# A change to a kernel

A Trainium2 kernel in raw Bass. Each change is traced through the code before it is run; then its result is given, and at the end why.

## The inputs

The reference program's inputs, by name, type and shape:

~~~text
x: float32 [1250, 768]
src: int32 [20000]
dst: int32 [20000]
edge_type_3: int32 [20000]
L0_gnn_W: float32 [768, 768]
L0_gnn_b: float32 [768]
L1_gnn_W1: float32 [3, 768, 768]
L1_gnn_q1: float32 [768, 4]
L1_gnn_k1: float32 [768, 4]
L1_gnn_b1: float32 [768]
L1_gnn_W2: float32 [3, 768, 768]
L1_gnn_q2: float32 [768, 1]
L1_gnn_k2: float32 [768, 1]
L1_gnn_b2: float32 [768]
~~~

## The kernel

This version passes the check below. Parts that the changes do not touch are left out, as marked.

~~~python
from contextlib import ExitStack
import concourse.bass as bass
from concourse import mybir
ALU = mybir.AluOpType
ACT = mybir.ActivationFunctionType
AX = mybir.AxisListType
F32 = mybir.dt.float32
BF16 = mybir.dt.bfloat16
F16 = mybir.dt.float16
I32 = mybir.dt.int32
ds = bass.ds
P = 128
N = 1250
E = 20000
D = 768
R = 3
NT = (N + P - 1) // P
NP_ = NT * P
KT = D // P
LAST = N - (NT - 1) * P
EP, EC = 125, 160
assert EP * EC == E
PAIR = 2 * P
MAXPAIRS = (E + NT * (PAIR - 1)) // PAIR
PAIRS_STEP = 3
NPAIR = R * NT * PAIRS_STEP
assert NPAIR >= MAXPAIRS + 2
T = 2 * NPAIR
HALF = D // 2
RING = 3
ROW = D + 4
ROUND = 12582912.0
NEG = -1.5e38
EPS_LN = 1e-5
EPS_Z = 1e-16
SLOPE = 0.2
def gnn_kernel(nc, x, src, dst, edge_type, W0, b0, W1, q1, k1, b1, W2, q2, k2, b2, out, debug=None):
    HEADS = {1: 4, 2: 1}
# ... lines 39 to 42 left out
    WIDTH = {0: D + 1, 1: D + HEADS[1], 2: D + HEADS[2]}
    rows = {l: nc.dram_tensor(f"rows{l}", [NP_ if l == 0 else R * NP_, WIDTH[l]], F32).ap() for l in (0, 1, 2)}
    keys = {l: nc.dram_tensor(f"keys{l}", [R * NP_, HEADS[l]], F32).ap() for l in (1, 2)}
    with ExitStack() as ctx:
        def sb(name, shape, dt=F32):
            return ctx.enter_context(nc.sbuf_tensor(name, shape, dt))
        def sem(name):
            return ctx.enter_context(nc.semaphore(name))
        ps = ctx.enter_context(nc.psum_tensor("ps", [P, 8, 512], F32))
        psf = ps[:, :, :].rearrange("p b c -> p (b c)")
        xs = sb("xs", [P, NT, D])
        hT = sb("hT", [P, KT, NP_])
        wreg = sb("wreg", [P, 2, KT, D])
        hw0 = wreg[:, :, :, :].rearrange("p a k d -> p (a k d)")[:, 0:NT * D].rearrange("p (t d) -> p t d", t=NT)
        stT = sb("stT", [P, T * P], BF16)
# ... lines 58 to 62 left out
        zw = sb("zw", [P, 2, 2, 4, P])
        negm = hn[:, 0, 0:4 * P].rearrange("p (a b c) -> p a b c", a=2, b=2)
        s16 = sb("s16", [P, 2, P], BF16)
        bias = sb("bias", [P, D])
        etmp = sb("etmp", [P, D])
        mtm = etmp[:, 0:NPAIR * 4]
        qv = etmp[:, NPAIR * 4:NPAIR * 4 + NT * 2 * R * 4].rearrange("p (t q) -> p t q", t=NT)
        stf = stT[:, :].bitcast(F32)
        at = [0]
        def temp(words, dt=F32, parts=P):
            v = stf[0:parts, at[0]:at[0] + words]
            at[0] += words
            assert at[0] <= T * P // 2
            return v if dt == F32 else v.bitcast(dt)
# ... lines 77 to 93 left out
        PB = 4
# ... lines 95 to 98 left out
        iota_f = sb("iota_f", [P, T])
        iota_h = sb("iota_h", [P, T], F16)
        iota_p = sb("iota_p", [P, 1])
        ident = sb("ident", [P, P])
        ident16 = sb("ident16", [P, P], BF16)
        zero16 = sb("zero16", [P, HALF + 2], BF16)
# ... lines 105 to 107 left out
        al = sb("al", [P, T * 4])
        fields = al[:, 0:2 * T].rearrange("p (f c) -> p f c", f=2)
        t_r = al[:, 2 * T:3 * T]
        t_s = al[:, 3 * T:4 * T]
        tl = sb("tl", [P, T])
        idx0 = sb("idx0", [P, T], I32)
        idxr = sb("idxr", [P, T], I32)
        idxs = sb("idxs", [P, 2 * RING], I32)
        kidx = sb("kidx", [P, 2, 2 * PAIRS_STEP], I32)
        rmask = sb("rmask", [P, T, R])
        pj = sb("pj", [P, NT, NPAIR])
        tot = sb("tot", [P, NT])
        cnt = sb("cnt", [P, NT])
        pstart = sb("pstart", [P, 2, NT + 6])
# ... lines 122 to 130 left out
        q16 = sb("q16", [P, NT, 3, R * 4], BF16)
        m16 = sb("m16", [P, NT, 3, 4], BF16)
        mx = sb("mx", [P, NT, 4])
        mxr = sb("mxr", [P, NT, 4])
        kb = sb("kb", [P, 2, 2 * PAIRS_STEP, 4])
        qs = sb("qs", [P, T * 4])
        me = qs
        atmp = sb("atmp", [P, 2 * PAIRS_STEP * 4])
        mt = sb("mt", [P, NPAIR * 4])
        z = sb("z", [P, 4])
        rz = sb("rz", [P, 4])
        qe = ringf[:, 0:T * R * 4]
# ... lines 143 to 149 left out
        pool_c = sem("pool_c")
# ... lines 151 to 157 left out
        slots_ready = sem("slots_ready")
# ... lines 159 to 161 left out
        p_ready = sem("p_ready")
        hw_ready = sem("hw_ready")
        dve_c = sem("dve_c")
# ... lines 165 to 170 left out
        turn = sem("turn")
# ... lines 172 to 175 left out
        s_w = {l: sem(f"s_w{l}") for l in (1, 2)}
        s_wb = {l: [sem(f"s_wb{l}_{i}") for i in range(2)] for l in (1, 2)}
        stage_in = {l: sem(f"stage_in{l}") for l in (1, 2)}
# ... lines 179 to 182 left out
        qe_done = {l: sem(f"qe_done{l}") for l in (1, 2)}
        qe_read = {l: sem(f"qe_read{l}") for l in (1, 2)}
        qs_ready = sem("qs_ready")
        k_in = {l: [sem(f"k_in{l}_{i}") for i in range(2)] for l in (1, 2)}
        k_used = {l: sem(f"k_used{l}") for l in (1, 2)}
        k_ix = sem("k_ix")
        al_step = {l: sem(f"al_step{l}") for l in (1, 2)}
        nm_step = {l: sem(f"nm_step{l}") for l in (1, 2)}
        z_in = {l: sem(f"z_in{l}") for l in (1, 2)}
        z_done = {l: sem(f"z_done{l}") for l in (1, 2)}
        z_read = {l: sem(f"z_read{l}") for l in (1, 2)}
        m16_ready = sem("m16_ready")
        me_done = {l: sem(f"me_done{l}") for l in (1, 2)}
        me_read = {l: sem(f"me_read{l}") for l in (1, 2)}
# ... lines 197 to 202 left out
        NW = 2 * R * KT
        tbank = [2 * (n % 2) for n in range(NW + NT)] + [4 + 2 * (n % 2) for n in range(2 * NT)]
        def tbuf(n):
            return psf[:, tbank[n] * 512:tbank[n] * 512 + D]
        def load_bounds(eng):
            eng.wait_ge(bounds_ready, 1)
            return [0] + [eng.value_load(bounds[0:1, j:j + 1], min_val=j, max_val=MAXPAIRS) for j in range(1, NT + 1)]
# ... lines 210 to 242 left out
            def relay(l):
                sp.sem_inc(g_in[l], 1)
                with sp.Fori(0, groups) as g:
                    for s in range(2 * RING):
                        sp.wait_ge(g_sem[l][s], 16 * (g + 1))
                        sp.sem_inc(g_in[l], 1)
            relay(0)
            def load_weights(l, r):
                sp.dma_start(wreg[:, r % 2, :, :], Wd[l][r].rearrange("(k p) n -> p k n", p=P)).then_inc(s_wb[l][r % 2], 16)
# ... lines 252 to 294 left out
        def _(pool):
            nc.gpsimd.iota(iota_f[:, :], [[1, T]], base=0, channel_multiplier=0, allow_small_or_imprecise_dtypes=True).then_inc(pool_c, 1)
            nc.gpsimd.iota(iota_h[:, :], [[1, T]], base=0, channel_multiplier=0, allow_small_or_imprecise_dtypes=True).then_inc(pool_c, 1)
            nc.gpsimd.iota(iota_p[:, :], [[0, 1]], base=0, channel_multiplier=1, allow_small_or_imprecise_dtypes=True).then_inc(pool_c, 1)
            nc.gpsimd.memset(half[:, :], -0.5).then_inc(pool_c, 1)
            nc.gpsimd.memset(zero16[:, :], 0.0).then_inc(pool_c, 1)
            nc.gpsimd.memset(ones[:, :], 1.0).then_inc(pool_c, 1)
            pool.wait_ge(pool_c, 6)
            pool.wait_ge(var_ready, 1)
            nc.gpsimd.tensor_tensor(rstd[:, :], vare[:, :], half[:, :], ALU.pow).then_inc(rstd_ready, 1)
            pool.wait_ge(deg_ready, 1)
            nc.gpsimd.tensor_tensor(dinv[:, :], deg[:, :], half[:, :], ALU.pow).then_inc(dinv_ready, 1)
            bnd = load_bounds(pool)
            groups = (bnd[NT] + (RING - 1)) // RING
            def gather_rows(l, idx, ix0):
                with pool.Fori(0, groups) as g:
                    pool.wait_ge(g_in[l], 2 * RING * g + 1)
                    nc.gpsimd.tensor_copy(idxs[:, :], idx[:, ds(g * (2 * RING), 2 * RING)]).then_inc(ix, 1)
                    pool.wait_ge(ix, g + (ix0 + 1))
                    pool.sem_inc(turn, 1)
                    for s in range(2 * RING):
                        if s % 2 == 0:
                            pool.wait_ge(w_used[l], g * (2 * RING) + (s + 2))
                            pool.sem_inc(turn, 1)
                        nc.gpsimd.indirect_dma_start(ring[:, s, 0:WIDTH[l]], None, rows[l], bass.IndirectOffsetOnAxis(idxs[:, s:s + 1], 0)).then_inc(g_sem[l][s], 16)
            pool.wait_ge(slots_ready, 1)
            pool.wait_ge(s_rows0, 16 * (NT + 1))
            gather_rows(0, idx0, 0)
            pool.wait_ge(var_ready, 2)
            nc.gpsimd.tensor_tensor(rstd[:, :], vare[:, :], half[:, :], ALU.pow).then_inc(rstd_ready, 1)
            ix_count = groups
            for l in (1, 2):
                pool.wait_ge(s_keys, 16 * R * l)
                pool.sem_inc(k_used[l], 2)
                with pool.Fori(0, R * NT // 2) as g:
                    for hf in range(2):
                        pool.wait_ge(k_used[l], 2 * g + (hf + 1))
                        nc.gpsimd.tensor_copy(kidx[:, hf, :], idxr[:, ds((2 * g + hf) * (2 * PAIRS_STEP), 2 * PAIRS_STEP)]).then_inc(k_ix, 1)
                        pool.wait_ge(k_ix, 2 * g + (hf + 1 + (l - 1) * R * NT))
                        pool.sem_inc(turn, 1)
                        for s in range(2 * PAIRS_STEP):
                            nc.gpsimd.indirect_dma_start(kb[:, hf, s, 0:HEADS[l]], None, keys[l], bass.IndirectOffsetOnAxis(kidx[:, hf, s:s + 1], 0)).then_inc(k_in[l][hf], 16)
                for hf in range(2):
                    pool.wait_ge(stage_out[l][hf], 16 * R * NT // 2)
                pool.wait_ge(rows_go[l], 1)
                gather_rows(l, idxr, ix_count)
                ix_count = ix_count + groups
        @block.scalar
        def _(act):
            def copy_t(n, out_ap, func=ACT.Copy):
                act.wait_ge(t_ready, n + 1)
                return nc.scalar.activation(out_ap, tbuf(n), func)
# ... lines 347 to 350 left out
            for l in (1, 2):
                act.wait_ge(wt_used, l * R * KT)
                nc.scalar.activation(wqk[l][:, :, :, :],
                                     ps[:, 3 + l, 0:KT * 2 * R * HEADS[l]].rearrange("p (k a q) -> p k a q", k=KT, a=2), ACT.Copy).then_inc(wq_copied, 1)
# ... lines 355 to 368 left out
            for l in (1, 2):
                H = HEADS[l]
# ... lines 371 to 389 left out
                if l == 1:
                    for j in range(NT):
                        act.wait_ge(elu_in, j + 1)
                        nc.scalar.activation(etmp[:, :], etmp[:, :], ACT.Exp).then_inc(elu_exp, 1)
                        if j >= 1:
                            copy_t(NW + 2 * NT + j - 1, hT[:, :, (j - 1) * P:j * P]).then_inc(t_free, 1)
                    copy_t(NW + 3 * NT - 1, hT[:, :, (NT - 1) * P:NT * P]).then_inc(t_free, 1)
        @block.vector
        def _(dve):
            chain = [0]
            def link(ins):
                chain[0] += 1
                ins.then_inc(dve_c, 1)
                dve.wait_ge(dve_c, chain[0])
            V = nc.vector
            V.memset(xs[96:P, NT - 1, :], 0.0).then_inc(xpad, 1)
            dve.wait_ge(pool_c, 6)
            V.tensor_scalar(ident[:, :], iota_f[:, 0:P], iota_p[:, 0:1], None, ALU.is_equal).then_inc(consts, 1)
            V.tensor_scalar(ident16[:, :], iota_f[:, 0:P], iota_p[:, 0:1], None, ALU.is_equal).then_inc(consts, 1)
            V.tensor_scalar(upper[:, :], iota_f[0:EP, 0:P], iota_p[0:EP, 0:1], None, ALU.is_gt).then_inc(consts, 1)
            V.memset(stage[:, :, :], 1.0).then_inc(consts, 1)
            dve.wait_ge(s_edges, 48)
# ... lines 412 to 436 left out
            while s < NT:
                V.tensor_copy(pstart[:, 1 - u, 1:s + 1], pstart[:, u, 1:s + 1])
                link(V.tensor_tensor(pstart[:, 1 - u, s + 1:NT + 1], pstart[:, u, s + 1:NT + 1], pstart[:, u, 1:NT + 1 - s], ALU.add))
                u, s = 1 - u, 2 * s
            V.tensor_copy(bounds[:, :], pstart[:, u, 0:NT + 1]).then_inc(bounds_ready, 1)
            link(V.scalar_tensor_tensor(base[:, :], pstart[:, u, 0:NT], float(PAIR), ps[:, 7, 0:NT], ALU.mult, ALU.add))
            link(V.tensor_scalar(base[:, :], base[:, :], -1.0, None, ALU.add))
# ... lines 444 to 448 left out
            link(V.tensor_scalar(slot_hi, t_b, -ROUND, None, ALU.add))
            link(V.scalar_tensor_tensor(slot_lo, slot_hi, -float(P), t_a, ALU.mult, ALU.add))
            dve.wait_ge(ranks_out, 1)
            for j in range(NT):
                link(V.tensor_scalar(pj[:, j, :], iota_f[:, 0:NPAIR], pstart[:, u, j:j + 1], NEG, ALU.is_lt, ALU.mult))
                link(V.tensor_scalar(mtm[:, 0:NPAIR], iota_f[:, 0:NPAIR], pstart[:, u, j + 1:j + 2], NEG, ALU.is_ge, ALU.mult))
                link(V.tensor_tensor(pj[:, j, :], pj[:, j, :], mtm[:, 0:NPAIR], ALU.add))
            def moments(j):
                V.bn_stats(stats[:, 0, :], xs[:, j, 0:HALF])
                link(V.bn_stats(stats[:, 1, :], xs[:, j, HALF:D]))
                link(V.bn_aggr(mv[:, j, :], stats[:, :, :].rearrange("p a c -> p (a c)")))
# ... lines 460 to 466 left out
            dve.wait_ge(rstd_ready, 1)
            def edge_columns(c0):
                for b in range(PB):
                    dve.wait_ge(perm_free, c0 + (b + 1))
                    V.tensor_scalar(oh_lo[:, b, :], iota_h[0:EP, 0:P], slot_lo[:, ds(c0 + b, 1)], None, ALU.is_equal)
                    V.tensor_scalar(oh_tg[:, b, :], iota_h[0:EP, 0:P], dloc[:, ds(c0 + b, 1)], None, ALU.is_equal)
                    V.tensor_scalar(oh_hi[:, b, 0, :], iota_h[0:EP, :], slot_hi[:, ds(c0 + b, 1)], field1[:, ds(c0 + b, 1)], ALU.is_equal, ALU.mult)
                    V.tensor_scalar(oh_hi[:, b, 1, :], iota_h[0:EP, :], slot_hi[:, ds(c0 + b, 1)], field2[:, ds(c0 + b, 1)], ALU.is_equal, ALU.mult).then_inc(perm_in, 1)
# ... lines 475 to 490 left out
            for r in range(R):
                V.tensor_scalar(rmask[:, :, r], t_r[:, :], float(r), None, ALU.is_equal)
            link(V.scalar_tensor_tensor(t_s[:, :], t_r[:, :], float(NP_), t_s[:, :], ALU.mult, ALU.add))
            V.tensor_copy(idxr[:, :], t_s[:, :]).then_inc(slots_ready, 1)
            dve.wait_ge(slots_ready, 1)
            bnd = load_bounds(dve)
            groups = (bnd[NT] + (RING - 1)) // RING
            def finish0(j):
                dve.wait_ge(w_used[0], 2 * bnd[j + 1] + 2 * RING)
                if j == 0:
                    dve.wait_ge(dinv_ready, 1)
                    dve.wait_ge(s_bias[0], 16)
                bk = 2 * (j % 2)
                link(V.scalar_tensor_tensor(etmp[:, :].rearrange("p (a c) -> p a c", a=2), hw0[:, j, :].rearrange("p (a c) -> p a c", a=2), dinv[:, j:j + 1], ps[:, bk:bk + 2, 0:HALF], ALU.mult, ALU.add))
                dve.sem_inc(acc_free[0], 1)
                link(V.scalar_tensor_tensor(xs[:, j, :], etmp[:, :], dinv[:, j:j + 1], xs[:, j, :], ALU.mult, ALU.add))
                V.tensor_tensor(xs[:, j, :], xs[:, j, :], bias[:, :], ALU.add).then_inc(x1_ready, 1)
                dve.wait_ge(x1_ready, j + 1)
                moments(j)
            for j in range(NT):
                with dve.Fori(bnd[j], bnd[j + 1]) as i:
                    for b in range(2):
                        t = 2 * i + b
                        if b == 0:
                            dve.wait_ge(st_ready, i + 1)
                        V.tensor_scalar(s16[:, b, :], iota_h[:, 0:P], tl[:, ds(t, 1)], None, ALU.is_equal).then_inc(o16_in, 1)
                        dve.wait_ge(g_in[0], t + 2)
                        dve.wait_ge(w_used[0], t + (2 * RING - 1))
                        V.tensor_scalar(zw[:, 0, b, 0, :], iota_f[:, 0:P], tl[:, ds(t, 1)], ring[:, ds((i % RING) * 2 + b, 1), D:D + 1].rearrange("p a c -> p (a c)"), ALU.is_equal, ALU.mult).then_inc(w_in[0], 1)
                if j >= 1:
                    finish0(j - 1)
            finish0(NT - 1)
            V.tensor_scalar(vare[:, :], mv[:, :, 1], EPS_LN, None, ALU.add).then_inc(var_ready, 1)
            for l in (1, 2):
                H = HEADS[l]
                if l == 1:
                    dve.wait_ge(rstd_ready, 2)
                    for j in range(NT):
                        dve.wait_ge(t_ready, NW + NT + j - 1)
                        V.tensor_scalar(hn[:, j % 2, :], xs[:, j, :], mv[:, j, 0:1], rstd[:, j:j + 1], ALU.subtract, ALU.mult).then_inc(hn_ready, 1)
                if l == 2:
                    dve.wait_ge(s_keys, 16 * R)
# ... lines 533 to 541 left out
                        link(V.tensor_tensor(qv[:, :, 0:R * H], qv[:, :, 0:R * H], q16[:, :, part, 0:R * H], ALU.subtract))
                dve.sem_inc(q16_ready, 1)
                dve.wait_ge(g_in[l - 1], 2 * RING * groups + 1)
                link(V.memset(qe[:, 0:T * R * H], 0.0))
                with dve.Fori(0, bnd[NT]) as i:
                    dve.wait_ge(qe_done[l], i + 1)
                    V.tensor_reduce(qe[:, ds(i * (2 * R * H), 2 * R * H)].rearrange("p (b q) -> p b q", b=2),
                                    ps[:, ds(i % 2 + 2, 1), 0:2 * 3 * R * H].rearrange("p o (b c q) -> p (o b) q c", b=2, c=3), AX.X, ALU.add).then_inc(qe_read[l], 1)
                dve.wait_ge(qe_read[l], bnd[NT] + 2)
                qe3 = qe[:, 0:T * R * H].rearrange("p (t h) -> p t h", h=H)
                link(V.tensor_tensor(qe3, qe3, rmask[:, :, :].rearrange("p t r -> p (t r)").unsqueeze(2).to_broadcast([P, T * R, H]), ALU.mult))
                V.tensor_reduce(qs[:, 0:T * H].rearrange("p (t h) -> p t h", h=H), qe[:, 0:T * R * H].rearrange("p (t r h) -> p t h r", r=R, h=H), AX.X, ALU.add).then_inc(rows_go[l], 1)
                dve.wait_ge(rows_go[l], 1)
                dve.sem_inc(z_in[l], 1)
                def maxima(r, n):
                    bk = 4 + 2 * (n % 2)
                    dve.wait_ge(z_done[l], r * (NT * PAIRS_STEP) + (n + 1))
                    V.tensor_reduce(mt[:, ds(r * (NT * PAIRS_STEP * H) + n * H, H)],
                                    psf[:, bk * 512:bk * 512 + 2 * H * P].rearrange("p (b h e) -> p h b e", b=2, h=H), AX.XY, ALU.max).then_inc(z_read[l], 1)
                with dve.Fori(0, R) as r:
                    for nt in range(NT):
                        hf = nt % 2
                        C = 2 * PAIRS_STEP
                        at_ = r * (NT * C * H) + nt * C * H
                        dve.wait_ge(k_in[l][hf], r * (16 * C * NT // 2) + 16 * C * (nt // 2 + 1))
                        V.tensor_tensor(atmp[:, 0:C * H].rearrange("p (c h) -> p c h", h=H), qs[:, ds(at_, C * H)].rearrange("p (c h) -> p c h", h=H), kb[:, hf, :, 0:H], ALU.add).then_inc(k_used[l], 1)
                        dve.wait_ge(k_used[l], r * NT + (nt + 3))
                        V.scalar_tensor_tensor(al[:, ds(at_, C * H)], atmp[:, 0:C * H], SLOPE, atmp[:, 0:C * H], ALU.mult, ALU.max).then_inc(al_step[l], 1)
                        dve.wait_ge(al_step[l], r * NT + (nt + 1))
                        for k in range(PAIRS_STEP):
                            n = nt * PAIRS_STEP + k
                            dve.wait_ge(z_in[l], r * (NT * PAIRS_STEP) + max(n, 1))
                            for b in range(2):
                                tt = r * (NT * C) + (nt * C + 2 * k + b)
                                V.tensor_scalar(negm[:, n % 2, b, :], iota_f[:, 0:P], tl[:, ds(tt, 1)], NEG, ALU.not_equal, ALU.mult).then_inc(nm_step[l], 1)
                            for b in range(2):
                                tt = r * (NT * C) + (nt * C + 2 * k + b)
                                dve.wait_ge(nm_step[l], r * (2 * NT * PAIRS_STEP) + (2 * n + b + 1))
                                for h in range(H):
                                    last = V.tensor_scalar(zw[:, n % 2, b, h, :], negm[:, n % 2, b, :], al[:, ds(tt * H + h, 1)], None, ALU.add)
                            last.then_inc(z_in[l], 1)
                            if n >= 1:
                                maxima(r, n - 1)
                    maxima(r, NT * PAIRS_STEP - 1)
                dve.wait_ge(z_read[l], NPAIR + 2)
                for j in range(NT):
                    m3 = mtm[:, 0:NPAIR * H].rearrange("p (h i) -> p h i", h=H)
                    link(V.tensor_tensor(m3, mt[:, 0:NPAIR * H].rearrange("p (i h) -> p h i", h=H), pj[:, j, :].unsqueeze(1).to_broadcast([P, H, NPAIR]), ALU.add))
                    link(V.tensor_reduce(mx[:, j, 0:H], m3, AX.X, ALU.max))
                link(V.tensor_copy(mxr[:, :, 0:H], mx[:, :, 0:H]))
                for part in range(3):
                    link(V.tensor_copy(m16[:, :, part, 0:H], mxr[:, :, 0:H]))
                    if part < 2:
                        link(V.tensor_tensor(mxr[:, :, 0:H], mxr[:, :, 0:H], m16[:, :, part, 0:H], ALU.subtract))
                link(V.memset(me[:, 0:T * H], 0.0))
                dve.sem_inc(m16_ready, 1)
                with dve.Fori(0, bnd[NT]) as i:
                    dve.wait_ge(me_done[l], i + 1)
                    V.tensor_reduce(me[:, ds(i * (2 * H), 2 * H)].rearrange("p (b q) -> p b q", b=2),
                                    ps[:, ds(i % 2, 1), 0:2 * 3 * H].rearrange("p o (b c q) -> p (o b) q c", b=2, c=3), AX.X, ALU.add).then_inc(me_read[l], 1)
                dve.wait_ge(me_read[l], bnd[NT] + 2)
                link(V.tensor_tensor(me[:, 0:T * H], al[:, 0:T * H], me[:, 0:T * H], ALU.subtract))
                V.tensor_scalar(me[:, 0:T * H], me[:, 0:T * H], 0.0, None, ALU.min).then_inc(al_ready, 1)
                dve.wait_ge(e_ready, l)
                def finish(j):
                    dve.wait_ge(w_used[l], 2 * bnd[j + 1] + 2 * RING)
                    if j == 0:
                        dve.wait_ge(s_bias[l], 16)
                    bk = 2 * (j % 2)
                    W = HALF // 2 + 1
# ... lines 612 to 644 left out
        def _(pe):
            mm = nc.tensor.matmul
            def transposes(n, tile):
                for k in range(KT):
                    last = nc.tensor.transpose(tbuf(n)[:, k * P:(k + 1) * P], tile(k), ident[:, :])
                last.then_inc(t_ready, 1)
# ... lines 651 to 653 left out
            def wq_tile(n):
                l, r, k = tiles[n]
                H = HEADS[l]
                pe.wait_ge(t_free, n + 1)
                o = ps[:, 3 + l, 0:KT * 2 * R * H].rearrange("p (k a r h) -> p k a r h", k=KT, a=2, r=R)[:, k, :, r, :]
                for f in range(KT):
                    last = mm(o, wt[n % 2][:, f * P:(f + 1) * P], qk[l][:, f, :, :], start=(f == 0), stop=(f == KT - 1))
                last.then_inc(wt_used, 1)
# ... lines 662 to 676 left out
            for nt in range(NT):
# ... lines 678 to 687 left out
                with pe.Fori(nt * (EC // NT // PB), (nt + 1) * (EC // NT // PB)) as g:
                    c = PB * g
                    for b in range(PB):
                        pe.wait_ge(perm_in, c + (b + 1))
                        mm(ps[:, 6, 0:2 * T], oh_lo[:, b, :], oh_hi[:, b, :, :].rearrange("p f c -> p (f c)"), start=False, stop=False, skip_group_check=True)
                        mm(ps[:, 7, 0:NT], oh_tg[:, b, :], bucket[:, :, ds(c + b, 1)].rearrange("p j c -> p (j c)"), start=False, stop=False, skip_group_check=True).then_inc(perm_free, 1)
                pe.wait_ge(t_free, n + 1)
                for h in range(2):
                    if nt >= 1:
                        pe.wait_ge(hw_ready, 2 * (nt - 1) + h + 1)
                    for k in range(KT):
                        last = mm(ps[:, 4 + h, 0:HALF], hT[:, k, nt * P:(nt + 1) * P], w0s[:, k, h * HALF:(h + 1) * HALF], start=(k == 0), stop=(k == KT - 1))
                    last.then_inc(p_ready, 1)
            bnd = load_bounds(pe)
            def open_acc(l, j):
                if j >= 2:
                    pe.wait_ge(acc_free[l], j - 1)
                for a in range(2):
                    mm(ps[:, 2 * (j % 2) + a, 0:HALF + 2], zero16[:, 0:P], zero16[:, :], start=True, stop=False, skip_group_check=True)
            pe.sem_inc(w_used[0], 2 * RING)
            pe.sem_inc(st_copied, 2)
            pe.sem_inc(st_ready, 1)
            for j in range(NT):
# ... lines 711 to 722 left out
            for l in (1, 2):
                H = HEADS[l]
                if l == 1:
                    pe.wait_ge(st_copied, bnd[NT] + 2)
                    for nt in range(NT):
                        n = NW + NT + nt
# ... lines 729 to 737 left out
                        last = mm(ps[:, 0, nt * 2 * R * H:(nt + 1) * 2 * R * H], hT[:, k, nt * P:(nt + 1) * P], wqk[l][:, k, :, :].rearrange("p a q -> p (a q)"), start=(k == 0), stop=(k == KT - 1))
                last.then_inc(qv_done, 1)
                pe.wait_ge(q16_ready, l)
                pe.sem_inc(qe_read[l], 2)
                for j in range(NT):
                    with pe.Fori(bnd[j], bnd[j + 1]) as i:
                        pe.wait_ge(qe_read[l], i + 1)
                        for b in range(2):
                            last = mm(ps[:, ds(i % 2 + 2, 1), b * 3 * R * H:(b + 1) * 3 * R * H].rearrange("p o (c q) -> p (o c) q", c=3), stT[:, ds((2 * i + b) * P, P)], q16[:, j, :, 0:R * H], start=True, stop=True)
                        last.then_inc(qe_done[l], 1)
                pe.wait_ge(qe_read[l], bnd[NT] + 2)
                pe.sem_inc(z_read[l], 2)
                pe.sem_inc(stage_in[l], 4)
                with pe.Fori(0, R) as r:
                    for nt in range(NT):
                        if nt == 0:
                            pe.wait_ge(s_w[l], r + 1)
                        for h in range(2):
                            pe.wait_ge(stage_in[l], r * (2 * NT) + (2 * nt + h + 1))
                            for k in range(KT):
                                last = mm(ps[:, 2 * (nt % 2) + h, 0:HALF], hT[:, k, nt * P:(nt + 1) * P], wreg[:, ds(r % 2, 1), k, h * HALF:(h + 1) * HALF].rearrange("p o c -> p (o c)"), start=(k == 0), stop=(k == KT - 1))
                            last.then_inc(p_ready, 1)
                        for k in range(PAIRS_STEP):
                            n = nt * PAIRS_STEP + k
                            pe.wait_ge(z_in[l], r * (NT * PAIRS_STEP) + (n + 2))
                            pe.wait_ge(z_read[l], r * (NT * PAIRS_STEP) + (n + 1))
                            bk = 4 + 2 * (n % 2)
                            for b in range(2):
                                for h in range(H):
                                    c = bk * 512 + (b * H + h) * P
                                    last = nc.tensor.transpose(psf[:, c:c + P], zw[:, n % 2, b, h, :], ident[:, :])
                            last.then_inc(z_done[l], 1)
                pe.wait_ge(m16_ready, l)
                pe.wait_ge(stage_in[l], 4 + 2 * R * NT)
                pe.sem_inc(me_read[l], 2)
                for j in range(NT):
                    with pe.Fori(bnd[j], bnd[j + 1]) as i:
                        pe.wait_ge(me_read[l], i + 1)
                        for b in range(2):
                            last = mm(ps[:, ds(i % 2, 1), b * 3 * H:(b + 1) * 3 * H].rearrange("p o (c q) -> p (o c) q", c=3), stT[:, ds((2 * i + b) * P, P)], m16[:, j, :, 0:H], start=True, stop=True)
                        last.then_inc(me_done[l], 1)
                pe.wait_ge(me_read[l], bnd[NT] + 2)
                pe.sem_inc(w_used[l], 2 * RING)
                for j in range(NT + 1):
                    if j < NT:
                        open_acc(l, j)
                        with pe.Fori(bnd[j], bnd[j + 1]) as i:
                            for b in range(2):
# ... lines 786 to 788 left out
                                W = HALF // 2 + 1
# ... lines 790 to 804 left out
_INS = ['x', 'src', 'dst', 'edge_type_3', 'L0_gnn_W', 'L0_gnn_b', 'L1_gnn_W1', 'L1_gnn_q1', 'L1_gnn_k1', 'L1_gnn_b1',
        'L1_gnn_W2', 'L1_gnn_q2', 'L1_gnn_k2', 'L1_gnn_b2']
def kernel(**inputs):
# ... lines 808 to 813 left out
    for name in _INS:
        a = _np.ascontiguousarray(inputs[name])
        arrays[f"in_{name}"] = a
        args.append(nc.dram_tensor(f"in_{name}", a.shape, _mybir.dt.from_np(a.dtype), kind="ExternalInput").ap())
    out = nc.dram_tensor("out_x", (N, D), F32, kind="ExternalOutput").ap()
# ... lines 819 to 822 left out
~~~

## The check

Each version is built for the chip and then run in the instruction-level simulator with its race detector on. The run must end, and the outputs must be finite and agree with the reference within bounds. A version can fail by a data race, a semaphore race, a deadlock, NaN or inf, wrong values, a read of memory that it has not written, or a refusal by the build. The simulator fills memory that was never written with NaN and refuses most reads of bytes that still belong to an earlier tile.

## Change 1, to the kernel above

~~~diff
--- before.py
+++ after.py
@@ -24,6 +24,13 @@
 MAXPAIRS = (E + NT * (PAIR - 1)) // PAIR
 PAIRS_STEP = 3
 NPAIR = R * NT * PAIRS_STEP
+KB = 2 * PAIRS_STEP
+SPREAD = 6
+SPREAD_W = 36
+MAX_AT = (1, 3, 5, 7, 8, 9)
+MAX_STEPS = (R - 1) * len(MAX_AT)
+assert MAX_STEPS >= NT and len(MAX_AT) % 2 == 0
+assert NPAIR % SPREAD == 0
 assert NPAIR >= MAXPAIRS + 2
 T = 2 * NPAIR
 HALF = D // 2
@@ -65,8 +72,7 @@
         s16 = sb("s16", [P, 2, P], BF16)
         bias = sb("bias", [P, D])
         etmp = sb("etmp", [P, D])
-        mtm = etmp[:, 0:NPAIR * 4]
-        qv = etmp[:, NPAIR * 4:NPAIR * 4 + NT * 2 * R * 4].rearrange("p (t q) -> p t q", t=NT)
+        qv = etmp[:, 0:NT * 2 * R * 4].rearrange("p (t q) -> p t q", t=NT)
         stf = stT[:, :].bitcast(F32)
         at = [0]
         def temp(words, dt=F32, parts=P):
@@ -111,11 +117,10 @@
         t_s = al[:, 3 * T:4 * T]
         tl = sb("tl", [P, T])
         idx0 = sb("idx0", [P, T], I32)
-        idxr = sb("idxr", [P, T], I32)
+        idxr = sb("idxr", [P, T + KB], I32)
         idxs = sb("idxs", [P, 2 * RING], I32)
         kidx = sb("kidx", [P, 2, 2 * PAIRS_STEP], I32)
         rmask = sb("rmask", [P, T, R])
-        pj = sb("pj", [P, NT, NPAIR])
         tot = sb("tot", [P, NT])
         cnt = sb("cnt", [P, NT])
         pstart = sb("pstart", [P, 2, NT + 6])
@@ -135,8 +140,9 @@
         kb = sb("kb", [P, 2, 2 * PAIRS_STEP, 4])
         qs = sb("qs", [P, T * 4])
         me = qs
-        atmp = sb("atmp", [P, 2 * PAIRS_STEP * 4])
-        mt = sb("mt", [P, NPAIR * 4])
+        atmp = sb("atmp", [P, KB * 4])
+        btmp = sb("btmp", [P, KB * 4])
+        ctmp = sb("ctmp", [P, KB * 4])
         z = sb("z", [P, 4])
         rz = sb("rz", [P, 4])
         qe = ringf[:, 0:T * R * 4]
@@ -188,6 +194,8 @@
         k_ix = sem("k_ix")
         al_step = {l: sem(f"al_step{l}") for l in (1, 2)}
         nm_step = {l: sem(f"nm_step{l}") for l in (1, 2)}
+        b_used = {l: sem(f"b_used{l}") for l in (1, 2)}
+        m_chain = {l: sem(f"m_chain{l}") for l in (1, 2)}
         z_in = {l: sem(f"z_in{l}") for l in (1, 2)}
         z_done = {l: sem(f"z_done{l}") for l in (1, 2)}
         z_read = {l: sem(f"z_read{l}") for l in (1, 2)}
@@ -299,7 +307,8 @@
             nc.gpsimd.memset(half[:, :], -0.5).then_inc(pool_c, 1)
             nc.gpsimd.memset(zero16[:, :], 0.0).then_inc(pool_c, 1)
             nc.gpsimd.memset(ones[:, :], 1.0).then_inc(pool_c, 1)
-            pool.wait_ge(pool_c, 6)
+            nc.gpsimd.memset(idxr[:, T:T + KB], 0).then_inc(pool_c, 1)
+            pool.wait_ge(pool_c, 7)
             pool.wait_ge(var_ready, 1)
             nc.gpsimd.tensor_tensor(rstd[:, :], vare[:, :], half[:, :], ALU.pow).then_inc(rstd_ready, 1)
             pool.wait_ge(deg_ready, 1)
@@ -323,17 +332,36 @@
             pool.wait_ge(var_ready, 2)
             nc.gpsimd.tensor_tensor(rstd[:, :], vare[:, :], half[:, :], ALU.pow).then_inc(rstd_ready, 1)
             ix_count = groups
+            kix_count = 0
             for l in (1, 2):
+                H = HEADS[l]
+                batches2 = (bnd[NT] + (2 * PAIRS_STEP - 1)) // (2 * PAIRS_STEP)
+                def ask_keys(hf, batch, n):
+                    nc.gpsimd.tensor_copy(kidx[:, hf, :], idxr[:, ds(batch * KB, KB)]).then_inc(k_ix, 1)
+                    pool.wait_ge(k_ix, n)
+                    pool.sem_inc(turn, 1)
+                    for s in range(KB):
+                        nc.gpsimd.indirect_dma_start(kb[:, hf, s, 0:H], None, keys[l], bass.IndirectOffsetOnAxis(kidx[:, hf, s:s + 1], 0)).then_inc(k_in[l][hf], 16)
+                def score(hf, g):
+                    batch = 2 * g + hf
+                    pool.wait_ge(k_in[l][hf], 16 * KB * g + 16 * KB)
+                    nc.gpsimd.tensor_tensor(atmp[:, 0:KB * H].rearrange("p (c h) -> p c h", h=H), qs[:, ds(batch * (KB * H), KB * H)].rearrange("p (c h) -> p c h", h=H), kb[:, hf, :, 0:H], ALU.add).then_inc(k_used[l], 1)
+                    pool.wait_ge(k_used[l], batch + 1)
+                    nc.gpsimd.tensor_scalar(btmp[:, 0:KB * H], atmp[:, 0:KB * H], 0.0, SLOPE, ALU.min, ALU.mult).then_inc(b_used[l], 1)
+                    nc.gpsimd.tensor_scalar(ctmp[:, 0:KB * H], atmp[:, 0:KB * H], 0.0, None, ALU.max).then_inc(b_used[l], 1)
+                    pool.wait_ge(b_used[l], 2 * batch + 2)
+                    nc.gpsimd.tensor_tensor(al[:, ds(batch * (KB * H), KB * H)], btmp[:, 0:KB * H], ctmp[:, 0:KB * H], ALU.add).then_inc(al_step[l], PAIRS_STEP)
+                    pool.wait_ge(al_step[l], PAIRS_STEP * batch + PAIRS_STEP)
                 pool.wait_ge(s_keys, 16 * R * l)
-                pool.sem_inc(k_used[l], 2)
-                with pool.Fori(0, R * NT // 2) as g:
-                    for hf in range(2):
-                        pool.wait_ge(k_used[l], 2 * g + (hf + 1))
-                        nc.gpsimd.tensor_copy(kidx[:, hf, :], idxr[:, ds((2 * g + hf) * (2 * PAIRS_STEP), 2 * PAIRS_STEP)]).then_inc(k_ix, 1)
-                        pool.wait_ge(k_ix, 2 * g + (hf + 1 + (l - 1) * R * NT))
-                        pool.sem_inc(turn, 1)
-                        for s in range(2 * PAIRS_STEP):
-                            nc.gpsimd.indirect_dma_start(kb[:, hf, s, 0:HEADS[l]], None, keys[l], bass.IndirectOffsetOnAxis(kidx[:, hf, s:s + 1], 0)).then_inc(k_in[l][hf], 16)
+                ask_keys(0, 0, kix_count + 1)
+                pool.wait_ge(qs_ready, l)
+                with pool.Fori(0, batches2) as g:
+                    ask_keys(1, 2 * g + 1, kix_count + (2 * g + 2))
+                    score(0, g)
+                    ask_keys(0, 2 * g + 2, kix_count + (2 * g + 3))
+                    score(1, g)
+                pool.wait_ge(k_in[l][0], 16 * KB * batches2 + 16 * KB)
+                kix_count = kix_count + (2 * batches2 + 1)
                 for hf in range(2):
                     pool.wait_ge(stage_out[l][hf], 16 * R * NT // 2)
                 pool.wait_ge(rows_go[l], 1)
@@ -403,7 +431,7 @@
                 dve.wait_ge(dve_c, chain[0])
             V = nc.vector
             V.memset(xs[96:P, NT - 1, :], 0.0).then_inc(xpad, 1)
-            dve.wait_ge(pool_c, 6)
+            dve.wait_ge(pool_c, 7)
             V.tensor_scalar(ident[:, :], iota_f[:, 0:P], iota_p[:, 0:1], None, ALU.is_equal).then_inc(consts, 1)
             V.tensor_scalar(ident16[:, :], iota_f[:, 0:P], iota_p[:, 0:1], None, ALU.is_equal).then_inc(consts, 1)
             V.tensor_scalar(upper[:, :], iota_f[0:EP, 0:P], iota_p[0:EP, 0:1], None, ALU.is_gt).then_inc(consts, 1)
@@ -449,10 +477,6 @@
             link(V.tensor_scalar(slot_hi, t_b, -ROUND, None, ALU.add))
             link(V.scalar_tensor_tensor(slot_lo, slot_hi, -float(P), t_a, ALU.mult, ALU.add))
             dve.wait_ge(ranks_out, 1)
-            for j in range(NT):
-                link(V.tensor_scalar(pj[:, j, :], iota_f[:, 0:NPAIR], pstart[:, u, j:j + 1], NEG, ALU.is_lt, ALU.mult))
-                link(V.tensor_scalar(mtm[:, 0:NPAIR], iota_f[:, 0:NPAIR], pstart[:, u, j + 1:j + 2], NEG, ALU.is_ge, ALU.mult))
-                link(V.tensor_tensor(pj[:, j, :], pj[:, j, :], mtm[:, 0:NPAIR], ALU.add))
             def moments(j):
                 V.bn_stats(stats[:, 0, :], xs[:, j, 0:HALF])
                 link(V.bn_stats(stats[:, 1, :], xs[:, j, HALF:D]))
@@ -491,10 +515,11 @@
             for r in range(R):
                 V.tensor_scalar(rmask[:, :, r], t_r[:, :], float(r), None, ALU.is_equal)
             link(V.scalar_tensor_tensor(t_s[:, :], t_r[:, :], float(NP_), t_s[:, :], ALU.mult, ALU.add))
-            V.tensor_copy(idxr[:, :], t_s[:, :]).then_inc(slots_ready, 1)
+            V.tensor_copy(idxr[:, 0:T], t_s[:, :]).then_inc(slots_ready, 1)
             dve.wait_ge(slots_ready, 1)
             bnd = load_bounds(dve)
             groups = (bnd[NT] + (RING - 1)) // RING
+            batches2 = (bnd[NT] + (2 * PAIRS_STEP - 1)) // (2 * PAIRS_STEP)
             def finish0(j):
                 dve.wait_ge(w_used[0], 2 * bnd[j + 1] + 2 * RING)
                 if j == 0:
@@ -521,6 +546,13 @@
                     finish0(j - 1)
             finish0(NT - 1)
             V.tensor_scalar(vare[:, :], mv[:, :, 1], EPS_LN, None, ALU.add).then_inc(var_ready, 1)
+            def gather_spread(l, out_, width, done, read):
+                n = 2 * SPREAD
+                with dve.Fori(0, NPAIR // SPREAD) as g:
+                    dve.wait_ge(done, SPREAD * g + SPREAD)
+                    V.tensor_reduce(out_[:, ds(g * (n * width), n * width)].rearrange("p (t q) -> p t q", t=n),
+                                    psf[:, ds((g % 2) * 512 + 6 * 512, n * SPREAD_W)].rearrange("p (t x) -> p t x", t=n)[:, :, 0:3 * width].rearrange("p t (c q) -> p t q c", c=3), AX.X, ALU.add).then_inc(read, SPREAD)
+                dve.wait_ge(read, NPAIR + 2 * SPREAD)
             for l in (1, 2):
                 H = HEADS[l]
                 if l == 1:
@@ -542,64 +574,51 @@
                         link(V.tensor_tensor(qv[:, :, 0:R * H], qv[:, :, 0:R * H], q16[:, :, part, 0:R * H], ALU.subtract))
                 dve.sem_inc(q16_ready, 1)
                 dve.wait_ge(g_in[l - 1], 2 * RING * groups + 1)
-                link(V.memset(qe[:, 0:T * R * H], 0.0))
-                with dve.Fori(0, bnd[NT]) as i:
-                    dve.wait_ge(qe_done[l], i + 1)
-                    V.tensor_reduce(qe[:, ds(i * (2 * R * H), 2 * R * H)].rearrange("p (b q) -> p b q", b=2),
-                                    ps[:, ds(i % 2 + 2, 1), 0:2 * 3 * R * H].rearrange("p o (b c q) -> p (o b) q c", b=2, c=3), AX.X, ALU.add).then_inc(qe_read[l], 1)
-                dve.wait_ge(qe_read[l], bnd[NT] + 2)
+                gather_spread(l, qe, R * H, qe_done[l], qe_read[l])
                 qe3 = qe[:, 0:T * R * H].rearrange("p (t h) -> p t h", h=H)
                 link(V.tensor_tensor(qe3, qe3, rmask[:, :, :].rearrange("p t r -> p (t r)").unsqueeze(2).to_broadcast([P, T * R, H]), ALU.mult))
                 V.tensor_reduce(qs[:, 0:T * H].rearrange("p (t h) -> p t h", h=H), qe[:, 0:T * R * H].rearrange("p (t r h) -> p t h r", r=R, h=H), AX.X, ALU.add).then_inc(rows_go[l], 1)
                 dve.wait_ge(rows_go[l], 1)
-                dve.sem_inc(z_in[l], 1)
-                def maxima(r, n):
-                    bk = 4 + 2 * (n % 2)
-                    dve.wait_ge(z_done[l], r * (NT * PAIRS_STEP) + (n + 1))
-                    V.tensor_reduce(mt[:, ds(r * (NT * PAIRS_STEP * H) + n * H, H)],
-                                    psf[:, bk * 512:bk * 512 + 2 * H * P].rearrange("p (b h e) -> p h b e", b=2, h=H), AX.XY, ALU.max).then_inc(z_read[l], 1)
-                with dve.Fori(0, R) as r:
-                    for nt in range(NT):
-                        hf = nt % 2
-                        C = 2 * PAIRS_STEP
-                        at_ = r * (NT * C * H) + nt * C * H
-                        dve.wait_ge(k_in[l][hf], r * (16 * C * NT // 2) + 16 * C * (nt // 2 + 1))
-                        V.tensor_tensor(atmp[:, 0:C * H].rearrange("p (c h) -> p c h", h=H), qs[:, ds(at_, C * H)].rearrange("p (c h) -> p c h", h=H), kb[:, hf, :, 0:H], ALU.add).then_inc(k_used[l], 1)
-                        dve.wait_ge(k_used[l], r * NT + (nt + 3))
-                        V.scalar_tensor_tensor(al[:, ds(at_, C * H)], atmp[:, 0:C * H], SLOPE, atmp[:, 0:C * H], ALU.mult, ALU.max).then_inc(al_step[l], 1)
-                        dve.wait_ge(al_step[l], r * NT + (nt + 1))
-                        for k in range(PAIRS_STEP):
-                            n = nt * PAIRS_STEP + k
-                            dve.wait_ge(z_in[l], r * (NT * PAIRS_STEP) + max(n, 1))
-                            for b in range(2):
-                                tt = r * (NT * C) + (nt * C + 2 * k + b)
-                                V.tensor_scalar(negm[:, n % 2, b, :], iota_f[:, 0:P], tl[:, ds(tt, 1)], NEG, ALU.not_equal, ALU.mult).then_inc(nm_step[l], 1)
-                            for b in range(2):
-                                tt = r * (NT * C) + (nt * C + 2 * k + b)
-                                dve.wait_ge(nm_step[l], r * (2 * NT * PAIRS_STEP) + (2 * n + b + 1))
-                                for h in range(H):
-                                    last = V.tensor_scalar(zw[:, n % 2, b, h, :], negm[:, n % 2, b, :], al[:, ds(tt * H + h, 1)], None, ALU.add)
-                            last.then_inc(z_in[l], 1)
-                            if n >= 1:
-                                maxima(r, n - 1)
-                    maxima(r, NT * PAIRS_STEP - 1)
-                dve.wait_ge(z_read[l], NPAIR + 2)
+                dve.sem_inc(qs_ready, 1)
+                def maxima(j):
+                    bk = 4 + 2 * (j % 2)
+                    dve.wait_ge(z_done[l], j + 1)
+                    V.tensor_reduce(mx[:, j, 0:H], psf[:, bk * 512:bk * 512 + 2 * H * P].rearrange("p (b h e) -> p h b e", b=2, h=H), AX.XY, ALU.max).then_inc(z_read[l], 1)
+                def mask(i, b):
+                    V.tensor_scalar(negm[:, ds(i % 2, 1), b, :].rearrange("p a c -> p (a c)"), iota_f[:, 0:P], tl[:, ds(2 * i + b, 1)], NEG, ALU.not_equal, ALU.mult).then_inc(nm_step[l], 1)
+                dve.sem_inc(m_chain[l], 1)
+                for b in range(2):
+                    V.tensor_scalar(negm[:, 0, b, :], iota_f[:, 0:P], tl[:, b:b + 1], NEG, ALU.not_equal, ALU.mult).then_inc(nm_step[l], 1)
                 for j in range(NT):
-                    m3 = mtm[:, 0:NPAIR * H].rearrange("p (h i) -> p h i", h=H)
-                    link(V.tensor_tensor(m3, mt[:, 0:NPAIR * H].rearrange("p (i h) -> p h i", h=H), pj[:, j, :].unsqueeze(1).to_broadcast([P, H, NPAIR]), ALU.add))
-                    link(V.tensor_reduce(mx[:, j, 0:H], m3, AX.X, ALU.max))
+                    run = zw[:, j % 2, :, 0:H, :]
+                    if j >= 2:
+                        dve.wait_ge(z_done[l], j - 1)
+                    V.memset(run, 2 * NEG).then_inc(m_chain[l], 2)
+                    with dve.Fori(bnd[j], bnd[j + 1]) as i:
+                        dve.wait_ge(al_step[l], i + 1)
+                        for b in range(2):
+                            dve.wait_ge(nm_step[l], 2 * i + (b + 1))
+                            dve.wait_ge(m_chain[l], 2 * i + (b + 1 + 2 * j + 2))
+                            for h in range(H):
+                                last = V.scalar_tensor_tensor(run[:, b, h, :], negm[:, ds(i % 2, 1), b, :].rearrange("p a c -> p (a c)"), al[:, ds((2 * i + b) * H + h, 1)], run[:, b, h, :], ALU.add, ALU.max)
+                            last.then_inc(m_chain[l], 1)
+                            mask(i + 1, b)
+                    dve.wait_ge(m_chain[l], 2 * bnd[j + 1] + (2 * j + 3))
+                    dve.sem_inc(z_in[l], 1)
+                    if j >= 1:
+                        maxima(j - 1)
+                maxima(NT - 1)
+                dve.sem_inc(z_in[l], MAX_STEPS - NT)
+                dve.sem_inc(z_read[l], 2)
+                dve.wait_ge(z_read[l], NT + 2)
                 link(V.tensor_copy(mxr[:, :, 0:H], mx[:, :, 0:H]))
                 for part in range(3):
                     link(V.tensor_copy(m16[:, :, part, 0:H], mxr[:, :, 0:H]))
                     if part < 2:
                         link(V.tensor_tensor(mxr[:, :, 0:H], mxr[:, :, 0:H], m16[:, :, part, 0:H], ALU.subtract))
-                link(V.memset(me[:, 0:T * H], 0.0))
+                dve.wait_ge(al_step[l], 6 * batches2)
                 dve.sem_inc(m16_ready, 1)
-                with dve.Fori(0, bnd[NT]) as i:
-                    dve.wait_ge(me_done[l], i + 1)
-                    V.tensor_reduce(me[:, ds(i * (2 * H), 2 * H)].rearrange("p (b q) -> p b q", b=2),
-                                    ps[:, ds(i % 2, 1), 0:2 * 3 * H].rearrange("p o (b c q) -> p (o b) q c", b=2, c=3), AX.X, ALU.add).then_inc(me_read[l], 1)
-                dve.wait_ge(me_read[l], bnd[NT] + 2)
+                gather_spread(l, me, H, me_done[l], me_read[l])
                 link(V.tensor_tensor(me[:, 0:T * H], al[:, 0:T * H], me[:, 0:T * H], ALU.subtract))
                 V.tensor_scalar(me[:, 0:T * H], me[:, 0:T * H], 0.0, None, ALU.min).then_inc(al_ready, 1)
                 dve.wait_ge(e_ready, l)
@@ -704,6 +723,19 @@
                     pe.wait_ge(acc_free[l], j - 1)
                 for a in range(2):
                     mm(ps[:, 2 * (j % 2) + a, 0:HALF + 2], zero16[:, 0:P], zero16[:, :], start=True, stop=False, skip_group_check=True)
+            def spread(parts, width, done, read):
+                pe.sem_inc(read, 2 * SPREAD)
+                for j in range(NT + 1):
+                    with pe.Fori(bnd[j], bnd[j + 1] if j < NT else NPAIR) as i:
+                        pe.wait_ge(read, i + 1)
+                        for b in range(2):
+                            o = psf[:, ds(((i // SPREAD) % 2) * 512 + (i % SPREAD) * (2 * SPREAD_W) + (6 * 512 + b * SPREAD_W), 3 * width)]
+                            if j < NT:
+                                last = mm(o.rearrange("p (c q) -> p c q", c=3), stT[:, ds((2 * i + b) * P, P)], parts[:, j, :, 0:width], start=True, stop=True)
+                            else:
+                                last = mm(o, zero16[:, 0:P], zero16[:, 0:3 * width], start=True, stop=True)
+                        last.then_inc(done, 1)
+                pe.wait_ge(read, NPAIR + 2 * SPREAD)
             pe.sem_inc(w_used[0], 2 * RING)
             pe.sem_inc(st_copied, 2)
             pe.sem_inc(st_ready, 1)
@@ -738,45 +770,36 @@
                         last = mm(ps[:, 0, nt * 2 * R * H:(nt + 1) * 2 * R * H], hT[:, k, nt * P:(nt + 1) * P], wqk[l][:, k, :, :].rearrange("p a q -> p (a q)"), start=(k == 0), stop=(k == KT - 1))
                 last.then_inc(qv_done, 1)
                 pe.wait_ge(q16_ready, l)
-                pe.sem_inc(qe_read[l], 2)
-                for j in range(NT):
-                    with pe.Fori(bnd[j], bnd[j + 1]) as i:
-                        pe.wait_ge(qe_read[l], i + 1)
-                        for b in range(2):
-                            last = mm(ps[:, ds(i % 2 + 2, 1), b * 3 * R * H:(b + 1) * 3 * R * H].rearrange("p o (c q) -> p (o c) q", c=3), stT[:, ds((2 * i + b) * P, P)], q16[:, j, :, 0:R * H], start=True, stop=True)
-                        last.then_inc(qe_done[l], 1)
-                pe.wait_ge(qe_read[l], bnd[NT] + 2)
+                spread(q16, R * H, qe_done[l], qe_read[l])
                 pe.sem_inc(z_read[l], 2)
                 pe.sem_inc(stage_in[l], 4)
-                with pe.Fori(0, R) as r:
+                def project(r, nt):
+                    for h in range(2):
+                        pe.wait_ge(stage_in[l], r * (2 * NT) + (2 * nt + h + 1))
+                        for k in range(KT):
+                            o = ds(r % 2, 1)
+                            last = mm(ps[:, 2 * (nt % 2) + h, 0:HALF], hT[:, k, nt * P:(nt + 1) * P], wreg[:, o, k, h * HALF:(h + 1) * HALF].rearrange("p o c -> p (o c)"), start=(k == 0), stop=(k == KT - 1))
+                        last.then_inc(p_ready, 1)
+                pe.wait_ge(s_w[l], 1)
+                for nt in range(NT):
+                    project(0, nt)
+                with pe.Fori(1, R) as r:
+                    pe.wait_ge(s_w[l], r + 1)
                     for nt in range(NT):
-                        if nt == 0:
-                            pe.wait_ge(s_w[l], r + 1)
-                        for h in range(2):
-                            pe.wait_ge(stage_in[l], r * (2 * NT) + (2 * nt + h + 1))
-                            for k in range(KT):
-                                last = mm(ps[:, 2 * (nt % 2) + h, 0:HALF], hT[:, k, nt * P:(nt + 1) * P], wreg[:, ds(r % 2, 1), k, h * HALF:(h + 1) * HALF].rearrange("p o c -> p (o c)"), start=(k == 0), stop=(k == KT - 1))
-                            last.then_inc(p_ready, 1)
-                        for k in range(PAIRS_STEP):
-                            n = nt * PAIRS_STEP + k
-                            pe.wait_ge(z_in[l], r * (NT * PAIRS_STEP) + (n + 2))
-                            pe.wait_ge(z_read[l], r * (NT * PAIRS_STEP) + (n + 1))
-                            bk = 4 + 2 * (n % 2)
+                        project(r, nt)
+                        if nt in MAX_AT:
+                            m = MAX_AT.index(nt)
+                            n = (r - 1) * len(MAX_AT) + m
+                            pe.wait_ge(z_in[l], n + 1)
+                            pe.wait_ge(z_read[l], n + 1)
                             for b in range(2):
                                 for h in range(H):
-                                    c = bk * 512 + (b * H + h) * P
-                                    last = nc.tensor.transpose(psf[:, c:c + P], zw[:, n % 2, b, h, :], ident[:, :])
+                                    c = (4 + 2 * (m % 2)) * 512 + (b * H + h) * P
+                                    last = nc.tensor.transpose(psf[:, c:c + P], zw[:, m % 2, b, h, :], ident[:, :])
                             last.then_inc(z_done[l], 1)
                 pe.wait_ge(m16_ready, l)
                 pe.wait_ge(stage_in[l], 4 + 2 * R * NT)
-                pe.sem_inc(me_read[l], 2)
-                for j in range(NT):
-                    with pe.Fori(bnd[j], bnd[j + 1]) as i:
-                        pe.wait_ge(me_read[l], i + 1)
-                        for b in range(2):
-                            last = mm(ps[:, ds(i % 2, 1), b * 3 * H:(b + 1) * 3 * H].rearrange("p o (c q) -> p (o c) q", c=3), stT[:, ds((2 * i + b) * P, P)], m16[:, j, :, 0:H], start=True, stop=True)
-                        last.then_inc(me_done[l], 1)
-                pe.wait_ge(me_read[l], bnd[NT] + 2)
+                spread(m16, H, me_done[l], me_read[l])
                 pe.sem_inc(w_used[l], 2 * RING)
                 for j in range(NT + 1):
                     if j < NT:
~~~

### Trace

1. Hunks in order.
 - Constants: KB=6, SPREAD=6, SPREAD_W=36, MAX_AT of six tiles, MAX_STEPS=12.
 - `mtm` goes and `qv` moves to the start of `etmp`.
 - `idxr` grows by KB; `pj` and `mt` go; `btmp` and `ctmp` arrive; semaphores `b_used` and `m_chain` arrive.
 - Pool: a seventh `pool_c` memset, then `ask_keys`/`score` in place of the key loop. `al` moves from Vector to Pool.
 - Vector: `pool_c` 7, the `pj` loop removed, `gather_spread` on banks 6 and 7, running maxima in `zw`, `maxima(j)` into `mx`, new counts on `z_in` and `z_read`.
 - Tensor: `spread`, `project`, and transposes at MAX_AT into banks 4-7.

2. Sizes. NT=10, NPAIR=90, T=180, MAXPAIRS=22550//256=88. `pj` and `mt` free far more than the two 96-byte rows and 24 index bytes take, so space shrinks.

3. Key batches. batches2 is at most (88+5)//6=15. At g=14 the batches are 28, 29 and the look-ahead 30, which reads `idxr[180:186]`. Those bytes come from `memset(idxr[:, T:T + KB], 0)`, so the indices are valid. The last `al` write is batch 29, slots 174-179.

4. Pool counts. `k_ix` reaches 1, then 2g+2 and 2g+3, ending at 2*batches2+1, which is what `kix_count` adds. `k_in[l][0]` gets 96 per ask, and `score(0, g)` waits for 96(g+1) with exactly g+1 asks issued. The final look-ahead is drained by `16 * KB * batches2 + 16 * KB`. Could `kb` or `atmp` be overwritten early? Each `score` waits on `k_used`, `b_used` and `al_step` before the next ask, so neither can. Those waits also cover the warning that Pool cores are not ordered across instructions.

5. `qs` against `me`, which share bytes. Pool reads `qs` only after `pool.wait_ge(qs_ready, l)`, raised after `rows_go`. Vector overwrites it only after `dve.wait_ge(al_step[l], 6 * batches2)`, and the total is 2*batches2*3. The `al` tail past the last batch holds earlier contents; only pairs below bnd[NT] matter, and those are covered.

6. `spread`. Pair 0 goes to bank 6 column 0, pair 5 to column 360, pair 6 to bank 7. The largest end is 360+36+36=432, inside one bank. `read` starts at 12: pairs 0-11 pass, and pair 12 needs 13, which arrives as 18 after the first reduce. The last group gives 12+15*6=102=NPAIR+12. Zero matmuls fill pairs bnd[NT] to 89, so every read column is written and the removed memsets are not missed. Nothing accumulates across matmuls, so `start=True` clearing a bank's bits does no harm.

7. Banks 6 and 7 before `spread`. They held transposes into `hT`; the query matmuls consume `hT`, and `q16_ready` follows them through `qv_done`. The lines 729-737 holding the direct wait are left out.

8. Running maxima. `m_chain` is 1, then 3 after the first memset; i=0 b=0 waits for 3, b=1 for 4, i=1 for 5. After tile 0 the count is 2*bnd[1]+3, the value waited for. Tile 1's memset adds 2 and its first wait is 2*bnd[1]+5. `nm_step` runs two masks ahead: wait 1, 2, then 3, 4. `mask(i + 1)` overwrites the buffer that i-1 read, already complete through `m_chain`. At i=87 `tl` index 177 is inside 180. `2 * NEG` is -3e38, finite in fp32 and bf16. From tile 2 the `zw` half is reused after `z_done` j-1.

9. Transposes. n=(r-1)*6+m; with six entries m%2 equals n%2, so the `zw` half matches tile n. Steps 10 and 11 are padding and need `z_in` 11 and 12, provided by `dve.sem_inc(z_in[l], MAX_STEPS - NT)`. No deadlock appears: r=0 projections do not depend on the maxima.

10. `z_read`. Tensor adds 2. Each `maxima` adds 1 when its reduce completes, giving 12 after `maxima(9)`. Tensor's step 11 waits for 12, meaning `maxima(9)` has finished with banks 6 and 7. Vector then waits for NT+2=12 before reading `mx`. But the new line `dve.sem_inc(z_read[l], 2)` stands between `maxima(NT - 1)` and that wait. Does it run only after the last reduce has completed?

11. `maxima(9)` ends in `V.tensor_reduce(...).then_inc(z_read[l], 1)`, and nothing waits for that increment before the two `sem_inc` lines. The Trainium skill's PSUM page says a sequencer instruction such as a semaphore operation waits only for earlier instructions to be dispatched, not completed. Elsewhere the kernel waits first: `link(...)` before `acc_free`, the `m_chain` wait before `z_in`.

12. Values after `maxima(8)`: 2+9=11. The bare increment can bring 13 while `maxima(9)` is in flight. `dve.wait_ge(z_read[l], NT + 2)` asks for 12 and can be met by the +2 (11 to 13), without the reduce's +1. Then `tensor_copy(mxr, mx)` reads `mx[:, 9]` with its write unordered. The VectorE page warns that the drain does not make such a same-engine read safe.

13. The same holds on Tensor: step 11's `pe.wait_ge(z_read[l], n + 1)` with n+1=12 can be met by the +2, leaving the transposes into banks 6 and 7 unordered with the last reduce's reads. Step 10 needs 11, met by `maxima(8)`. The padding steps would have had their counts, 11 and 12, without the extra 2, so no later wait absorbs it.

14. Remaining places. `me_read`, `m16_ready` and the 4+2*R*NT stage wait keep their counts. `finish` is partly left out and unchanged.

15. Weighing. The arithmetic of batches, banks and maxima closes. The fault is on `z_read`: two increments from Vector with no order between them, either of which satisfies Tensor's wait for 12. So a semaphore race is forecast first, with a data race on `mx` or banks 6-7 as the next likeliest label.

Verdict before the run: it fails with a semaphore race (chance of passing: 13 in 100).

### Result

The version failed with a data race.

~~~text
RaceCondition: Single-core race (core 0)
READ(mx) without proper synchronization with prior op WRITE(mx) which is DVE instruction #2036, but this READ is only synchronized with DVE instructions through #2034.
Prior Instruction I-5704 : DVE TensorReduce wait:S[z_done1]>=9 out=[dt.float32@mx_set+32:[[40, 128], [1, 4]]] in=[dt.float32@ps_set+2048:[[4096, 128], [128, 4], [512, 2], [1, 128]]] op=AluOpType.max axis=AxisListType.XY  update:S[z_read1]++1
Current Instruction I-5710 : DVE TensorCopy wait:S[z_read1]>=12 out=[dt.float32@mxr_set:[[40, 128], [1, 40]]] in=[dt.float32@mx_set:[[40, 128], [1, 40]]]  update:S[dve_c]++1
~~~

## Trying a fix

Steps 10 to 13 found it. The message sharpens step 12: offset 32 names `maxima(8)`, so Tensor's 2, eight reduces and the bare 2 already give the 12 that I-5710 awaits. The increment must go; without it, 12 requires all ten reduces.

~~~diff
--- before.py
+++ after.py
@@ -610,5 +610,4 @@
                 maxima(NT - 1)
                 dve.sem_inc(z_in[l], MAX_STEPS - NT)
-                dve.sem_inc(z_read[l], 2)
                 dve.wait_ge(z_read[l], NT + 2)
                 link(V.tensor_copy(mxr[:, :, 0:H], mx[:, :, 0:H]))
~~~

Without the bare increment, `z_read` reaches 12 only when all ten reduces have completed, so the copy of `mx` is ordered. Tensor's padding steps still find 11 after `maxima(8)` and 12 after `maxima(9)`, so neither deadlocks. The main risk is a second fault behind the stop in layer 1: the score gather into banks 6 and 7, layer 2's key counts, or a left-out use of `z_read`. The printed counts close, so a pass is likely. Chance of passing: 82 in 100.

The patched version passed the check.

The pass confirms that the bare increment was the fault and that the remaining counts hold under the check; the patched version was not run on a chip. It cures the fault: the waits for 11 and 12 now need nine and ten reduces. No order is added beyond those that were missing, and no other part of the change is given up; the printed padding steps ask for no more than 12.

## Why change 1 failed

A wait for a count names no producer: it proves the last reduce only when the increments that can arrive before that reduce completes stay below the count. Before the change this held, with Tensor's 2 plus 90 reduces against `NPAIR + 2`; the added line made 14 against 12. The VectorE page says that one intervening op removed the stale read, which favours `maxima(9)`, directly before the copy, as the chip's victim. A chip would be exposed too (not run).

The trace in hindsight. Steps 10 to 13 reached the right line, but step 15 ranked a semaphore race above the data race that the run reported.

Step 12 is wrong where "Values after `maxima(8)`: 2+9=11" takes that reduce as complete. `maxima(9)` waits only for `z_done` 10, and Tensor's step 9 needs `z_read` 10, which is 2+8. Nothing there waits for `maxima(8)`, the write named in the message.

Step 13's "Step 10 needs 11, met by `maxima(8)`" fails likewise: 2+8 and the bare 2 are 12, so the padding transposes into banks 4 and 5 can also overtake that reduce, a second exposure beside banks 6 and 7 (not run). The patched version has neither.

Step 14 is wrong that `me_read` keeps its counts: it went from 2 and `bnd[NT] + 2` to 12 and `NPAIR + 2 * SPREAD`. The new counts balance, as step 6 shows, so this played no part in the failure.

To carry over. When a change moves or adds a bare increment that primes a counting semaphore, sum every increment to it and check that the final wait equals the total; where each counted operation adds 1, any surplus lets the wait pass with that many of the last counted operations unfinished.
